# A change to a kernel

A Trainium2 kernel in Tile for eight cores. Each change is traced through the code before it is run; then its result is given, and at the end why.

## The inputs

From the reference program:

~~~python
kernel_name = 'mk_recurrent_d1_jaxref_r8_5989d0'
_drawn_inputs = setup_float32
def setup_float32(seed: int=0):
    np.random.seed(seed)
    _w = jnp.asarray
    def _L0_attn_setup():
        import jax, jax.numpy as jnp
        import numpy as np
        import math
        B, S, DM = (1, 256, 512)
        H, HKV, HD = (32, 8, 128)
        EPS = 1e-06
        NEG_INF = -1e+30
        def _alibi_slopes(n_heads: int) -> np.ndarray:
            start = 2 ** (-2 ** (-(math.log2(n_heads) - 3)))
            return np.array([start * start ** i for i in range(n_heads)], dtype=np.float32)
        def _rmsnorm(t, w):
            tf = t.astype(jnp.float32)
            inv = jax.lax.rsqrt(jnp.mean(tf * tf, axis=-1, keepdims=True) + EPS)
            return (tf * inv * w).astype(t.dtype)
        key = jax.random.key(0)
        ks = jax.random.split(key, 5)
        std = 0.02
        return {'x': jax.random.normal(ks[0], (B, S, DM), dtype=jnp.float32), 'Wq': jax.random.normal(ks[1], (H * HD, DM), dtype=jnp.float32) * std, 'Wk': jax.random.normal(ks[2], (HKV * HD, DM), dtype=jnp.float32) * std, 'Wv': jax.random.normal(ks[3], (HKV * HD, DM), dtype=jnp.float32) * std, 'Wo': jax.random.normal(ks[4], (H * HD, DM), dtype=jnp.float32).T * (std / math.sqrt(2 * 32)), 'q_norm_w': jnp.ones((HD,), dtype=jnp.float32), 'k_norm_w': jnp.ones((HD,), dtype=jnp.float32)}
    _L0_attn_in = _L0_attn_setup()
    def _L0_ffn_setup():
        import jax, jax.numpy as jnp
        import numpy as np
        ALPHA = 32
        R = 16
        SCALING = ALPHA / R
        key = jax.random.key(0)
        k1, k2, k3, k4 = jax.random.split(key, 4)
        B_, S, D = (4, 256, 512)
        H, r, O = (8, R, 512)
        x = jax.random.normal(k1, (B_, S, D), dtype=jnp.float32)
        A = jax.random.normal(k2, (H, r, D), dtype=jnp.float32) * 0.02
        Bm = jax.random.normal(k3, (H, O, r), dtype=jnp.float32) * 0.02
        Wr = jax.random.normal(k4, (H, D), dtype=jnp.float32) * 0.02
        br = jnp.zeros((H,), dtype=jnp.float32)
        return {'x': x, 'A': A, 'B': Bm, 'Wr': Wr, 'br': br}
    _L0_ffn_in = _L0_ffn_setup()
    _d = {'L0_attn_x': _L0_attn_in['x'], 'L0_attn_Wq': _L0_attn_in['Wq'], 'L0_attn_Wk': _L0_attn_in['Wk'], 'L0_attn_Wv': _L0_attn_in['Wv'], 'L0_attn_Wo': _L0_attn_in['Wo'], 'L0_attn_q_norm_w': _L0_attn_in['q_norm_w'], 'L0_attn_k_norm_w': _L0_attn_in['k_norm_w'], 'L0_ffn_A': _L0_ffn_in['A'], 'L0_ffn_B': _L0_ffn_in['B'], 'L0_ffn_Wr': _L0_ffn_in['Wr'], 'L0_ffn_br': _L0_ffn_in['br']}
    _x0 = _d['L0_attn_x']
    _d['L0_attn_x'] = jax.random.normal(jax.random.fold_in(jax.random.key(0), 1), (2, 512, 512), dtype=_x0.dtype)
    del _x0
    return _d
def setup_float32(seed=0):
    import zlib
    import numpy as np
    out = dict(_drawn_inputs(seed))
    spreads = {'L0_attn_q_norm_w': (1.0, 0.6), 'L0_attn_k_norm_w': (1.0, 0.6), 'L0_ffn_br': (0.0, 0.8)}
    factors = {'L0_attn_Wq': 8.0,
     'L0_attn_Wk': 8.0,
     'L0_attn_Wv': 8.0,
     'L0_attn_Wo': 8.0,
     'L0_ffn_A': 8.0,
     'L0_ffn_B': 8.0,
     'L0_ffn_Wr': 8.0}
    for name, (base, spread) in spreads.items():
        noise = np.random.default_rng([zlib.crc32(name.encode()), seed]).standard_normal(out[name].shape)
        drawn = base * np.exp(spread * noise) if base else spread * noise
        out[name] = jnp.asarray(drawn.astype(out[name].dtype))
    for name, factor in factors.items():
        out[name] = (out[name] * factor).astype(out[name].dtype)
    return out
def setup_inputs():
    return {k: jnp.asarray(v).astype(jnp.bfloat16) for k, v in setup_float32(0).items()}
~~~

## The kernel

This version passes the check below. Lines that stand in the diff are not repeated here, as marked.

~~~python
import ml_dtypes
import numpy as np
from concourse import mybir
import concourse.bass as bass
from concourse.libnrt import get_dma_mask_from_physical, logical_to_physical_core_id, PhysicalAddress
BF = mybir.dt.bfloat16
F32 = mybir.dt.float32
AF = mybir.ActivationFunctionType
# ... lines 9 to 15 stand in the diff
    return {
        "L0_attn_x": ("core_a", None, None),
        "L0_attn_Wq": (j, None),
        "L0_attn_Wk": (j, None),
        "L0_attn_Wv": (j, None),
        "L0_attn_Wo": (None, j),
        "L0_ffn_B": (None, j, None),
    }
def _ranks(arm):
    lg = arm.logical
    base = lg - lg % 8
    return lg % 8, [logical_to_physical_core_id(base + r, arm.node_id_4, trn_type="TRN2") for r in range(8)]
def _engines(src, dst, lo, n):
# ... lines 29 to 34 stand in the diff
    x, wq, wk, wv, wo = (ins["L0_attn_" + n] for n in ("x", "Wq", "Wk", "Wv", "Wo"))
    fa, fb, wr, br = (ins["L0_ffn_" + n] for n in ("A", "B", "Wr", "br"))
    qw, kw = ins["L0_attn_q_norm_w"], ins["L0_attn_k_norm_w"]
    pos = np.arange(P)
    rel = pos[None, :] - pos[:, None]
    tab_np = np.zeros((4, P, 2, 4, 4, P), np.float32)
    for c in range(4):
        for i in range(8):
            for d in range(4):
                dd = rel + P * d
                tab_np[c, :, i // 4, d, i % 4, :] = np.where(dd >= 0, np.exp(SHIFT - 2.0 ** (-0.25 * (8 * c + i + 1)) * dd), 0.0)
# ... lines 46 to 55 stand in the diff
        nc.sync.dma_start(out=xt[:, 0:1, :], in_=xv[:, 0:1, :])
        nc.scalar.dma_start(out=xt[:, 1:2, :], in_=xv[:, 1:2, :])
        nc.sync.dma_start(out=xt[:, 2:3, :], in_=xv[:, 2:3, :])
        nc.scalar.dma_start(out=xt[:, 3:4, :], in_=xv[:, 3:4, :])
# ... lines 60 to 81 stand in the diff
        nc.sync.dma_start(out=wrn[:], in_=wr[:, :])
        brt = cst.tile([P, 8], BF, name="brt")
        nc.sync.dma_start(out=brt[:], in_=br[:].partition_broadcast(P))
        fbn = cst.tile([P, 8, 16], BF, name="fbn")
        nc.sync.dma_start(out=fbn[:], in_=fb[:, :, :].rearrange("h o r -> o h r"))
        won = [cst.tile([P, 2, 1024], BF, name=f"won{i}") for i in range(2)]
# ... lines 88 to 280 stand in the diff
                b, j = r // 4, r % 4
                ts = []
                for o in range(4):
                    pa = PhysicalAddress.from_phys(ph[4 * b + o])
                    ts.append(bass.RemoteDMATransfer(
                        dma_engine_mask=_engines(ph[r], ph[4 * b + o], 4 * o, 4),
# ... lines 287 to 293 stand in the diff
            f1 = wrk.tile([P, P], F32, name="f1")
            nc.vector.tensor_tensor(f1[:], f0[:, 0, :], f0[:, 1, :], OP.add)
            nc.vector.tensor_tensor(f1[:], f1[:], gate[:, qb, :], OP.mult)
            fin = wrk.tile([P, P], BF, name="fin")
            nc.vector.tensor_tensor(fin[:], f1[:], xs[:, qb, :], OP.add)
            s_ga = cc.sems[4 + qb]
            for arm in tc.SwitchCoreId([ET.Pool], n=512):
                r, ph = _ranks(arm)
                b, j = r // 4, r % 4
                pa = PhysicalAddress.from_phys(ph[0])
                cc.remote_dma_fused([bass.RemoteDMATransfer(
# ... lines 305 to 326 stand in the diff
~~~

## The check

Each version is built for the chip and then run in the instruction-level simulator with its race detector on. The run must end, and the outputs must be finite and agree with the reference within bounds. A version can fail by a data race, a semaphore race, a deadlock, NaN or inf, wrong values, a read of memory that it has not written, or a refusal by the build. The simulator fills memory that was never written with NaN and refuses most reads of bytes that still belong to an earlier tile. Tile gives a tile its slot at its first write; tiles of one tag take their slots in the order in which the code first writes them, while other ready work may be reordered; a deadlock over slots is found when the kernel is built. The race detector takes semaphore waits and drains, with what follows from them, as order. Queue order serves between TensorE's matmuls and transposes, except in the row-tile case below; on another engine it does not order a compute instruction's write after an earlier compute instruction's read, whatever the distance. It also counts as data races, when nothing orders them, two engines on one PSUM bank and 32-partition quadrant, reads included; two matmuls from different row tiles of one tiling mode into one bank and quadrant; and two Pool instructions in which different Q7 cores both read or both write the same 16 partitions, the cores being counted from each operand's start partition. A wait on an engine's compute instruction covers its earlier compute instructions. Most reads of SBUF or PSUM bytes last written under another tensor's name are refused, padding included.

## Change 1, to the kernel above

~~~diff
--- before.py
+++ after.py
@@ -9,7 +9,8 @@
 OP = mybir.AluOpType
 AX = mybir.AxisListType
 ET = mybir.EngineType
-SHIFT = 31.0
+SHIFT = 13.0
+GUARD = 68.0 ** 2 / 128.0
 P = 128
 def input_shard_spec():
     j = ("core_b", "hbm")
@@ -29,6 +30,72 @@
     m = get_dma_mask_from_physical(src, dst)
     e = [k for k in range(16) if m >> k & 1]
     return sum(1 << k for k in e[lo:lo + n])
+class _Plan:
+    LAG = 0.13
+    def __init__(self, banks):
+        self.banks = banks
+        self.tasks = {}
+    def add(self, name, eng, deps=(), fn=None, take=None, give=(), ready=0.0, extra=0.0):
+        opts = eng if isinstance(eng, list) else [eng]
+        self.tasks[name] = dict(name=name, opts=opts, deps=tuple(deps), fn=fn, take=take, give=give, ready=ready, extra=extra)
+    def solve(self):
+        T = self.tasks
+        users = {n: [] for n in T}
+        for n, t in T.items():
+            for d in t["deps"]:
+                users[d].append(n)
+        rank = {}
+        def depth(n):
+            if n not in rank:
+                t = T[n]
+                rank[n] = min(c for _, c in t["opts"]) + t["extra"] + self.LAG + max([depth(u) for u in users[n]], default=0.0)
+            return rank[n]
+        for n in T:
+            depth(n)
+        givers = {}
+        for n, t in T.items():
+            for a in t["give"]:
+                givers.setdefault(a, set()).add(n)
+        slots = {b: [0.0] * k for b, k in self.banks.items()}
+        free, end, used, left, order = {}, {}, {}, set(T), []
+        while left:
+            cand = []
+            for n in left:
+                t = T[n]
+                if any(d not in end for d in t["deps"]):
+                    continue
+                base = max([end[d] + self.LAG for d in t["deps"]] + [t["ready"]])
+                if t["take"]:
+                    if not slots[t["take"]]:
+                        continue
+                    base = max(base, min(slots[t["take"]]) + self.LAG)
+                e, c = min(t["opts"], key=lambda o: max(base, free.get(o[0], 0.0)) + o[1])
+                cand.append((max(base, free.get(e, 0.0)), -rank[n], n, e, c))
+            assert cand, "no task can start: " + " ".join(sorted(left))
+            first = min(c[0] for c in cand)
+            best = min(cand)
+            same = [c for c in cand if c[3] == best[3] and c[0] <= first + 0.03]
+            start, _, n, e, c = min(same, key=lambda c: c[1])
+            t = T[n]
+            if t["take"]:
+                sl = slots[t["take"]]
+                sl.remove(min(sl))
+                used[n] = t["take"]
+            free[e] = start + c
+            end[n] = start + c + t["extra"]
+            for a in t["give"]:
+                givers[a].discard(n)
+                if not givers[a]:
+                    slots[used[a]].append(max(end[m] for m in T if a in T[m]["give"] and m in end))
+            order.append((start, len(order), n, e))
+            left.discard(n)
+        order.sort()
+        self.length = max(end.values())
+        return [(n, e) for _, _, n, e in order]
+    def issue(self):
+        for n, e in self.solve():
+            if self.tasks[n]["fn"]:
+                self.tasks[n]["fn"](e)
 def kernel(tc, ins, outs):
     nc = tc.nc
     out = outs[0]
@@ -46,10 +113,11 @@
     tab_t = nc.inline_tensor(tab_np.astype(ml_dtypes.bfloat16), name="decay")
     with (
         tc.sbuf_pool(name="cst", bufs=1) as cst,
-        tc.sbuf_pool(name="wrk", bufs=6) as wrk,
-        tc.psum_pool(name="psA", bufs=3) as psA,
-        tc.psum_pool(name="psB", bufs=3) as psB,
+        tc.sbuf_pool(name="wrk", bufs=8) as wrk,
+        tc.psum_pool(name="psR", bufs=2) as psR,
+        tc.psum_pool(name="psS", bufs=2) as psS,
         tc.psum_pool(name="psT", bufs=2) as psT,
+        tc.psum_pool(name="psV", bufs=2) as psV,
     ):
         xt = cst.tile([P, 4, 512], BF, name="xt")
         xv = x[0].rearrange("(t p) d -> p t d", p=P)
@@ -60,22 +128,21 @@
         nc.scalar.preload_act_table_set("natural_log_exp_and_others")
         wkn = cst.tile([P, 2, 512], BF, name="wkn")
         nc.sync.dma_start(out=wkn[:], in_=wk[:, :].rearrange("(g p) d -> p g d", p=P))
+        wqn = [cst.tile([P, 2, 512], BF, name=f"wqn{i}") for i in range(4)]
+        wqv = wq[:, :].rearrange("(i g p) d -> i p g d", i=4, p=P)
+        wvn = cst.tile([P, 2, 512], BF, name="wvn")
         qk_w = cst.tile([P, 2], BF, name="qk_w")
+        nc.sync.dma_start(out=wqn[0][:], in_=wqv[0])
         nc.sync.dma_start(out=qk_w[:, 0:1], in_=qw[:].rearrange("(p o) -> p o", o=1))
         nc.sync.dma_start(out=qk_w[:, 1:2], in_=kw[:].rearrange("(p o) -> p o", o=1))
-        wqn = [cst.tile([P, 2, 512], BF, name=f"wqn{i}") for i in range(4)]
-        wqv = wq[:, :].rearrange("(i g p) d -> i p g d", i=4, p=P)
-        nc.sync.dma_start(out=wqn[0][:], in_=wqv[0])
         nc.sync.dma_start(out=wqn[1][:], in_=wqv[1])
+        nc.sync.dma_start(out=wvn[:], in_=wv[:, :].rearrange("(g p) d -> p g d", p=P))
         pid = nc.sync.partition_id()
+        nc.sync.dma_start(out=wqn[2][:], in_=wqv[2])
         dtab = [cst.tile([P, 4, 4, P], BF, name=f"dtab{g}") for g in range(2)]
         tabv = tab_t[bass.ds(pid % 4, 1)].rearrange("o p g d h q -> g (o p) d h q")
-        wvn = cst.tile([P, 2, 512], BF, name="wvn")
-        nc.sync.dma_start(out=wvn[:], in_=wv[:, :].rearrange("(g p) d -> p g d", p=P))
+        nc.sync.dma_start(out=wqn[3][:], in_=wqv[3])
         nc.sync.dma_start(out=dtab[0][:], in_=tabv[0])
-        nc.sync.dma_start(out=wqn[2][:], in_=wqv[2])
-        nc.sync.dma_start(out=wqn[3][:], in_=wqv[3])
-        nc.sync.dma_start(out=dtab[1][:], in_=tabv[1])
         fan = cst.tile([P, 512], BF, name="fan")
         nc.sync.dma_start(out=fan[:], in_=fa[:, :, :].rearrange("h r d -> (h r) d"))
         wrn = cst.tile([8, 512], BF, name="wrn")
@@ -88,193 +155,311 @@
         wov = wo[:, :].rearrange("(i g p) d -> i p g d", i=2, p=P)
         for i in range(2):
             nc.sync.dma_start(out=won[i][:], in_=wov[i])
+        nc.sync.dma_start(out=dtab[1][:], in_=tabv[1])
         xs = cst.tile([P, 4, P], BF, name="xs")
         nc.sync.dma_start(out=xs[:], in_=xv[:, :, bass.ds((pid % 4) * P, P)])
+        ones = cst.tile([P, P], BF, name="ones")
+        nc.vector.memset(ones[:], 1.0)
         warm = cst.tile([P, 512], BF, name="warm")
         nc.vector.memset(warm[:], 0.0)
-        ones = cst.tile([P, P], BF, name="ones")
-        nc.vector.memset(ones[:], 1.0)
         epsq = cst.tile([P, 3], F32, name="epsq")
         nc.vector.memset(epsq[:, 0:1], 1e-6)
         nc.vector.memset(epsq[:, 1:2], 1e-5)
         nc.vector.memset(epsq[:, 2:3], P * 1e-6)
+        hot = cst.tile([P, 16], BF, name="hot")
+        nc.vector.memset(hot[:], 0.0)
+        nc.vector.memset(hot[:, 0:16:5], 1.0)
         ident = cst.tile([P, P], BF, name="ident")
         nc.gpsimd.affine_select(out=ident[:], in_=ones[:], pattern=[[1, P]], compare_op=OP.is_equal, fill=0.0, base=0, channel_multiplier=-1)
         vt = cst.tile([P, 4, 2, 129], BF, name="vt")
         nc.gpsimd.memset(vt[:, :, :, 128:129], 1.0)
         wqk = cst.tile([P, 1], F32, name="wqk")
         nc.gpsimd.tensor_tensor(wqk[:], qk_w[:, 0:1], qk_w[:, 1:2], OP.mult)
+        wab = cst.tile([P, 1], F32, name="wab")
+        gd = cst.tile([P, 2], BF, name="gd")
+        nc.gpsimd.memset(gd[:, 0:1], 1.0)
         big = cst.tile([P, 4, 2, 512], BF, name="big")
         recv = cst.tile([P, 4, 4, P], BF, name="recv")
-        for i in range(12):
-            ps = psB.tile([P, 512], F32, name="psb")
-            nc.tensor.matmul(ps[:], lhsT=ones[:], rhs=warm[:], start=True, stop=True)
+        def warm_up(n):
+            for i in range(n):
+                ps = psV.tile([P, 512], F32, name="psv")
+                nc.tensor.matmul(ps[:], lhsT=ones[:], rhs=warm[:], start=True, stop=True)
+        plan = _Plan({"R": 2, "S": 2, "V": 2, "T": 2})
+        add = plan.add
+        pool = {"R": (psR, "psr"), "S": (psS, "pss"), "V": (psV, "psv"), "T": (psT, "pst")}
+        eng = {"dve": nc.vector, "pool": nc.gpsimd}
+        bank = {}
+        def take(name, tag, shape, dt):
+            p, nm = pool[tag]
+            bank[name] = p.tile(shape, dt, name=nm)
+            return bank[name]
+        def copy(e, dst, src):
+            if e == "act":
+                nc.scalar.copy(dst, src)
+            else:
+                eng[e].tensor_copy(dst, src)
+        EV512 = [("dve", 0.35), ("act", 0.5)]
+        EV1024 = [("dve", 0.61), ("act", 0.92)]
+        EVF = [("dve", 0.61), ("act", 0.49)]
         st = cst.tile([P, 4, 6], F32, name="st")
         mv = cst.tile([P, 4, 2], F32, name="mv")
         rstd = cst.tile([P, 4], F32, name="rstd")
         xn = cst.tile([P, 4, 512], BF, name="xn")
         xnT = cst.tile([P, 4, 512], BF, name="xnT")
-        def stats(t):
-            nc.vector.bn_stats(out=st[:, t, :], in_=xt[:, t, :])
-            nc.vector.bn_aggr(out=mv[:, t, :], in_=st[:, t, :])
+        def ln(t):
             r = rstd[:, t:t + 1]
-            nc.scalar.activation(out=r, in_=mv[:, t, 1:2], func=AF.Ln, bias=epsq[:, 1:2])
-            nc.scalar.activation(out=r, in_=r, func=AF.Exp, scale=-0.5)
-        def norm(t):
-            nc.vector.tensor_scalar(xn[:, t, :], xt[:, t, :], mv[:, t, 0:1], rstd[:, t:t + 1], OP.subtract, OP.mult)
-            ps = psA.tile([P, 4, P], BF, name="ps")
-            for c in range(4):
-                nc.tensor.transpose(ps[:, c, :], xn[:, t, c * P:(c + 1) * P], ident[:])
-            nc.scalar.copy(xnT[:, :, t * P:(t + 1) * P], ps[:])
-        with tc.manual_schedule(engines={ET.Activation, ET.DVE}):
-            stats(0)
-            stats(1)
-            norm(0)
-            stats(2)
-            norm(1)
-            stats(3)
-            norm(2)
-            norm(3)
-        def transpose_rows(nat, nm, eng):
-            wt = cst.tile([P, 2, 4, P], BF, name=nm)
-            ps = psT.tile([P, 2, 4, P], BF, name="psT")
-            for g in range(2):
+            def stats(e):
+                nc.vector.bn_stats(out=st[:, t, :], in_=xt[:, t, :])
+                nc.vector.bn_aggr(out=mv[:, t, :], in_=st[:, t, :])
+            def rs(e):
+                nc.scalar.activation(out=r, in_=mv[:, t, 1:2], func=AF.Ln, bias=epsq[:, 1:2])
+                nc.scalar.activation(out=r, in_=r, func=AF.Exp, scale=-0.5)
+            def norm(e):
+                nc.vector.tensor_scalar(xn[:, t, :], xt[:, t, :], mv[:, t, 0:1], r, OP.subtract, OP.mult)
+            def tr(e):
+                ps = take(f"xT{t}", "R", [P, 4, P], BF)
                 for c in range(4):
-                    nc.tensor.transpose(ps[:, g, c, :], nat[:, g, c * P:(c + 1) * P], ident[:])
-            if eng == "v":
-                nc.vector.tensor_copy(wt[:], ps[:])
-            else:
-                nc.scalar.copy(wt[:], ps[:])
-            return wt
-        def project(wt, g):
-            ps = psA.tile([P, 512], F32, name="ps")
+                    nc.tensor.transpose(ps[:, c, :], xn[:, t, c * P:(c + 1) * P], ident[:])
+            add(f"st{t}", ("dve", 0.75), fn=stats, ready=2.4 + 0.4 * t)
+            add(f"rs{t}", ("act", 0.42), [f"st{t}"], rs)
+            add(f"xn{t}", ("dve", 0.33), [f"rs{t}"], norm)
+            add(f"xT{t}", ("pe", 0.4), [f"xn{t}"], tr, take="R")
+            add(f"xc{t}", EV512, [f"xT{t}"], lambda e: copy(e, xnT[:, :, t * P:(t + 1) * P], bank[f"xT{t}"][:]), give=[f"xT{t}"])
+        for t in range(4):
+            ln(t)
+        XC = [f"xc{t}" for t in range(4)]
+        wT = {}
+        def weight(nm, nat, ready):
+            wT[nm] = cst.tile([P, 2, 4, P], BF, name="wT" + nm)
+            def tr(e):
+                ps = take("wt" + nm, "T", [P, 2, 4, P], BF)
+                for g in range(2):
+                    for c in range(4):
+                        nc.tensor.transpose(ps[:, g, c, :], nat[:, g, c * P:(c + 1) * P], ident[:])
+            add("wt" + nm, ("pe", 0.55), [], tr, take="T", ready=ready)
+            add("we" + nm, EV1024, ["wt" + nm], lambda e: copy(e, wT[nm][:], bank["wt" + nm][:]), give=["wt" + nm])
+        weight("k", wkn, 4.4)
+        weight("q0", wqn[0], 5.2)
+        weight("q1", wqn[1], 6.0)
+        weight("v", wvn, 6.8)
+        weight("q2", wqn[2], 7.6)
+        weight("q3", wqn[3], 8.4)
+        def project(name, wt, g):
+            ps = take(name, "R", [P, 512], F32)
             for c in range(4):
                 nc.tensor.matmul(ps[:], lhsT=wt[:, g, c, :], rhs=xnT[:, c, :], start=(c == 0), stop=(c == 3))
-            return ps
         kT = cst.tile([P, 2, 512], BF, name="kT")
+        ksq = cst.tile([P, 2, 512], BF, name="ksq")
+        ksc = cst.tile([P, 8], F32, name="ksc")
+        kmn = cst.tile([P, 1], F32, name="kmn")
+        kbad = cst.tile([P, 1], BF, name="kbad")
+        flag = cst.tile([P, 1], F32, name="flag")
+        rcs = cst.tile([P, 8, 4, 1], F32, name="rcs")
+        def guard_row(e):
+            nc.vector.tensor_tensor(wab[:], wqk[:], wqk[:], OP.mult)
+            nc.vector.tensor_scalar(gd[:, 1:2], wab[:], -1.0, GUARD, OP.mult, OP.add)
+        add("gd", ("dve", 0.2), [], guard_row, ready=6.0)
+        def key(g):
+            add(f"kp{g}", ("pe", 1.07), XC + ["wek"], lambda e: project(f"kp{g}", wT["k"], g), take="R")
+            add(f"ksq{g}", ("act", 0.49), [f"kp{g}"], lambda e: nc.scalar.activation(out=ksq[:, g, :], in_=bank[f"kp{g}"][:], func=AF.Square), give=[f"kp{g}"])
+            add(f"kT{g}", ("dve", 0.66), [f"kp{g}"], lambda e: nc.vector.tensor_scalar(kT[:, g, :], bank[f"kp{g}"][:], wqk[:], None, OP.mult), give=[f"kp{g}"])
+        key(0)
+        key(1)
+        def k_sums(e):
+            pk = take("ks", "S", [P, 8, 2], F32)
+            for g in range(2):
+                for kb in range(4):
+                    nc.tensor.matmul(pk[:, 4 * g + kb, :], lhsT=ksq[:, g, kb * P:(kb + 1) * P], rhs=gd[:], start=True, stop=True)
+        def k_scale(e):
+            nc.scalar.activation(out=ksc[:], in_=bank["ks"][:, :, 0], func=AF.Ln, scale=1.0, bias=epsq[:, 2:3])
+            nc.scalar.activation(out=ksc[:], in_=ksc[:], func=AF.Exp, scale=-0.5)
+        def k_bad(e):
+            nc.vector.tensor_reduce(kmn[:], bank["ks"][:, :, 1], AX.X, OP.min)
+            nc.vector.tensor_scalar(kbad[:], kmn[:], 0.0, None, OP.is_lt)
+        def k_count(e):
+            nc.tensor.matmul(take("kc", "S", [P, 1], F32)[:], lhsT=ones[:], rhs=kbad[:], start=True, stop=True)
+        def k_flag(e):
+            nc.vector.tensor_scalar(flag[:], bank["kc"][:], 0.5, None, OP.is_lt)
+            nc.vector.tensor_scalar(ksc[:], ksc[:], flag[:], None, OP.mult)
+        add("ks", ("pe", 0.25), ["ksq0", "ksq1", "gd"], k_sums, take="S")
+        add("kl", ("act", 0.35), ["ks"], k_scale, give=["ks"])
+        add("kb", ("dve", 0.3), ["ks"], k_bad, give=["ks"])
+        add("kc", ("pe", 0.06), ["kb"], k_count, take="S")
+        add("kf", ("dve", 0.3), ["kc", "kl"], k_flag, give=["kc"])
         qT = [cst.tile([P, 4, 512], BF, name=f"qT{g}") for g in range(2)]
-        ksc = cst.tile([P, 8], F32, name="ksc")
-        wkT = transpose_rows(wkn, "wkT", "v")
-        pk = psB.tile([P, 8], F32, name="psb")
+        qraw = [cst.tile([P, 4, 512], BF, name=f"qraw{g}") for g in range(2)]
+        ivb = [cst.tile([P, 4, 512], F32, name=f"ivb{g}") for g in range(2)]
+        iv = [cst.tile([4, 512], F32, name=f"iv{g}") for g in range(2)]
+        sqs = {}
+        def query(i):
+            g, h = i // 4, i % 4
+            raw = qraw[g][:, h, :]
+            w = f"q{i // 2}"
+            def square(e):
+                sqs[i] = wrk.tile([P, 512], BF, name="sq")
+                eng[e].tensor_tensor(sqs[i][:], raw, raw, OP.mult)
+            def qsum(e):
+                ps = take(f"qm{4 * g}", "T", [P, 512], F32) if h == 0 else bank[f"qm{4 * g}"]
+                nc.tensor.matmul(ps[0:4, :], lhsT=hot[:, 4 * h:4 * h + 4], rhs=sqs[i][:], start=(h == 0), stop=(h == 3))
+            add(f"qp{i}", ("pe", 1.07), XC + ["we" + w], lambda e: project(f"qp{i}", wT[w], i % 2), take="R")
+            add(f"qc{i}", EVF, [f"qp{i}"], lambda e: copy(e, raw, bank[f"qp{i}"][:]), give=[f"qp{i}"])
+            add(f"qs{i}", [("dve", 0.35), ("pool", 1.13)], [f"qc{i}"], square)
+            add(f"qm{i}", ("pe", 0.27), [f"qs{i}"] + ([f"qm{i - 1}"] if h else []), qsum, take=None if h else "T")
+            add(f"qd{i}", ("sp", 0.75), [f"qn{g}"], lambda e: nc.sync.dma_start(out=ivb[g][:, h, :], in_=iv[g][h:h + 1, :].unsqueeze(1).to_broadcast([1, P, 512])), extra=1.7)
+            add(f"qx{i}", ("dve", 0.61), [f"qd{i}"], lambda e: nc.vector.tensor_tensor(qT[g][:, h, :], raw, ivb[g][:, h, :], OP.mult))
+        def qnorm(g):
+            def fn(e):
+                nc.scalar.activation(out=iv[g][:], in_=bank[f"qm{4 * g}"][0:4, :], func=AF.Ln, scale=1.0 / P, bias=epsq[0:4, 0:1])
+                nc.scalar.activation(out=iv[g][:], in_=iv[g][:], func=AF.Exp, scale=-0.5)
+            add(f"qn{g}", ("act", 1.15), [f"qm{4 * g + 3}"], fn, give=[f"qm{4 * g}"])
         for g in range(2):
-            ps = project(wkT, g)
-            sq = wrk.tile([P, 512], BF, name="sq")
-            nc.scalar.activation(out=sq[:], in_=ps[:], func=AF.Square)
-            nc.vector.tensor_scalar(kT[:, g, :], ps[:], wqk[:], None, OP.mult)
-            for kb in range(4):
-                nc.tensor.matmul(pk[:, 4 * g + kb:4 * g + kb + 1], lhsT=sq[:, kb * P:(kb + 1) * P], rhs=ones[:, 0:1], start=True, stop=True)
-        nc.scalar.activation(out=ksc[:], in_=pk[:], func=AF.Ln, scale=1.0, bias=epsq[:, 2:3])
-        nc.scalar.activation(out=ksc[:], in_=ksc[:], func=AF.Exp, scale=-0.5)
-        def head(wt, g, dst):
-            ps = project(wt, g)
-            sq = wrk.tile([P, 512], BF, name="sq")
-            nc.scalar.activation(out=sq[:], in_=ps[:], func=AF.Square)
-            ss = psB.tile([P, 512], F32, name="psb")
-            nc.tensor.matmul(ss[:], lhsT=ones[:], rhs=sq[:], start=True, stop=True)
-            iv = wrk.tile([P, 512], F32, name="iv")
-            nc.scalar.activation(out=iv[:], in_=ss[:], func=AF.Ln, scale=1.0 / P, bias=epsq[:, 0:1])
-            nc.scalar.activation(out=iv[:], in_=iv[:], func=AF.Exp, scale=-0.5)
-            nc.vector.tensor_tensor(dst, ps[:], iv[:], OP.mult)
-        for i in range(2):
-            w = transpose_rows(wqn[i], f"wqT{i}", "v")
-            for g in range(2):
-                head(w, g, qT[0][:, 2 * i + g, :])
-        wvT = transpose_rows(wvn, "wvT", "v")
-        for h in range(2):
-            ps = psA.tile([P, 2, 2, P], F32, name="ps")
-            for t in range(2):
-                for c in range(4):
-                    nc.tensor.matmul(ps[:, t, :, :], lhsT=xnT[:, c, (2 * h + t) * P:(2 * h + t + 1) * P], rhs=wvT[:, :, c, :], start=(c == 0), stop=(c == 3))
-            nc.vector.tensor_copy(vt[:, 2 * h:2 * h + 2, :, 0:128], ps[:])
+            for i in range(4 * g, 4 * g + 4):
+                query(i)
+            qnorm(g)
+        def value(h):
+            def fn(e):
+                ps = take(f"vp{h}", "R", [P, 2, 2, P], F32)
+                for t in range(2):
+                    for c in range(4):
+                        nc.tensor.matmul(ps[:, t, :, :], lhsT=xnT[:, c, (2 * h + t) * P:(2 * h + t + 1) * P], rhs=wT["v"][:, :, c, :], start=(c == 0), stop=(c == 3))
+            add(f"vp{h}", ("pe", 1.1), [f"xc{2 * h}", f"xc{2 * h + 1}", "wev"], fn, take="R")
+            add(f"vc{h}", EVF, [f"vp{h}"], lambda e: copy(e, vt[:, 2 * h:2 * h + 2, :, 0:128], bank[f"vp{h}"][:]), give=[f"vp{h}"])
+        value(0)
+        value(1)
         art = cst.tile([P, 4, 136], BF, name="art")
-        ps = psT.tile([P, 4, 136], BF, name="psT")
-        for c in range(4):
-            nc.tensor.transpose(ps[:, c, 0:128], fan[:, c * P:(c + 1) * P], ident[:])
-            nc.tensor.transpose(ps[:, c, 128:136], wrn[:, c * P:(c + 1) * P], ident[0:8, 0:8])
-        nc.vector.tensor_copy(art[:], ps[:])
         fbT = cst.tile([P, P], BF, name="fbT")
-        ps = psT.tile([P, P], BF, name="psT")
-        nc.tensor.transpose(ps[:], fbn[:].rearrange("p h r -> p (h r)"), ident[:])
-        nc.vector.tensor_copy(fbT[:], ps[:])
         low = cst.tile([P, 4, 136], F32, name="low")
-        for h in range(2):
-            ps = psA.tile([P, 2, 136], F32, name="ps")
-            for t in range(2):
-                for c in range(4):
-                    nc.tensor.matmul(ps[:, t, :], lhsT=xnT[:, c, (2 * h + t) * P:(2 * h + t + 1) * P], rhs=art[:, c, :], start=(c == 0), stop=(c == 3))
-            nc.vector.tensor_copy(low[:, 2 * h:2 * h + 2, :], ps[:])
-        for i in range(2, 4):
-            w = transpose_rows(wqn[i], f"wqT{i}", "v")
-            for g in range(2):
-                head(w, g, qT[1][:, 2 * (i - 2) + g, :])
-        nc.gpsimd.memset(big[:], 0.0)
-        def ffn_gate():
-            lg = cst.tile([P, 4, 8], F32, name="lg")
+        lg = cst.tile([P, 4, 8], F32, name="lg")
+        mx = cst.tile([P, 4], F32, name="mx")
+        sm = cst.tile([P, 4], F32, name="sm")
+        ls = cst.tile([P, 4, P], BF, name="ls")
+        lsT = cst.tile([P, 4, P], BF, name="lsT")
+        sg = cst.tile([P, 4, P], F32, name="sg")
+        gate = cst.tile([P, 4, P], F32, name="gate")
+        def f_w1(e):
+            ps = take("fw1", "T", [P, 4, 136], BF)
+            for c in range(4):
+                nc.tensor.transpose(ps[:, c, 0:128], fan[:, c * P:(c + 1) * P], ident[:])
+                nc.tensor.transpose(ps[:, c, 128:136], wrn[:, c * P:(c + 1) * P], ident[0:8, 0:8])
+        def f_w2(e):
+            nc.tensor.transpose(take("fw2", "T", [P, P], BF)[:], fbn[:].rearrange("p h r -> p (h r)"), ident[:])
+        def f_low(h):
+            def fn(e):
+                ps = take(f"fl{h}", "R", [P, 2, 136], F32)
+                for t in range(2):
+                    for c in range(4):
+                        nc.tensor.matmul(ps[:, t, :], lhsT=xnT[:, c, (2 * h + t) * P:(2 * h + t + 1) * P], rhs=art[:, c, :], start=(c == 0), stop=(c == 3))
+            add(f"fl{h}", ("pe", 0.6), XC + ["fw1c"], fn, take="R")
+            add(f"flc{h}", [("dve", 0.35), ("act", 0.3)], [f"fl{h}"], lambda e: copy(e, low[:, 2 * h:2 * h + 2, :], bank[f"fl{h}"][:]), give=[f"fl{h}"])
+        def f_r1(e):
             nc.vector.tensor_tensor(lg[:], low[:, :, 128:136], brt[:].unsqueeze(1).to_broadcast([P, 4, 8]), OP.add)
-            mx = cst.tile([P, 4], F32, name="mx")
             nc.vector.tensor_reduce(mx[:], lg[:], AX.X, OP.max)
             nc.vector.tensor_tensor(lg[:], lg[:], mx[:].unsqueeze(2).to_broadcast([P, 4, 8]), OP.subtract)
-            nc.scalar.activation(out=lg[:], in_=lg[:], func=AF.Exp)
-            sm = cst.tile([P, 4], F32, name="sm")
+        def f_r3(e):
             nc.vector.tensor_reduce(sm[:], lg[:], AX.X, OP.add)
             nc.vector.reciprocal(sm[:], sm[:])
             nc.vector.tensor_tensor(lg[:], lg[:], sm[:].unsqueeze(2).to_broadcast([P, 4, 8]), OP.mult)
-            ls = cst.tile([P, 4, P], BF, name="ls")
+        def f_r4(e):
             for t in range(4):
-                nc.vector.tensor_tensor(ls[:, t, :].rearrange("p (h r) -> p h r", h=8), low[:, t, 0:128].rearrange("p (h r) -> p h r", h=8), lg[:, t, :].unsqueeze(2).to_broadcast([P, 8, 16]), OP.mult)
-            ps = psT.tile([P, 4, P], BF, name="psT")
+                nc.gpsimd.tensor_tensor(ls[:, t, :].rearrange("p (h r) -> p h r", h=8), low[:, t, 0:128].rearrange("p (h r) -> p h r", h=8), lg[:, t, :].unsqueeze(2).to_broadcast([P, 8, 16]), OP.mult)
+        def f_s(e):
+            ps = take("fs", "T", [P, 4, P], BF)
             for t in range(4):
                 nc.tensor.transpose(ps[:, t, :], ls[:, t, :], ident[:])
-            lsT = cst.tile([P, 4, P], BF, name="lsT")
-            nc.vector.tensor_copy(lsT[:], ps[:])
-            ps = psA.tile([P, 4, P], F32, name="ps")
+        def f_g(e):
+            ps = take("fg", "R", [P, 4, P], F32)
             for t in range(4):
                 nc.tensor.matmul(ps[:, t, :], lhsT=lsT[:, t, :], rhs=fbT[:], start=True, stop=True)
-            sg = cst.tile([P, 4, P], F32, name="sg")
-            nc.vector.tensor_scalar(sg[:], ps[:], -16.0, 40.0, OP.mult, OP.min)
+        def f_g2(e):
             nc.scalar.activation(out=sg[:], in_=sg[:], func=AF.Exp)
             nc.scalar.activation(out=sg[:], in_=sg[:], func=AF.Ln, bias=1.0)
             nc.scalar.activation(out=sg[:], in_=sg[:], func=AF.Exp, scale=-1.0)
-            gate = cst.tile([P, 4, P], F32, name="gate")
-            nc.vector.scalar_tensor_tensor(gate[:], ps[:], 16.0, sg[:], OP.mult, OP.mult)
-            return gate
+        add("fw1", ("pe", 0.35), [], f_w1, take="T", ready=11.5)
+        add("fw1c", EV512, ["fw1"], lambda e: copy(e, art[:], bank["fw1"][:]), give=["fw1"])
+        add("fw2", ("pe", 0.07), [], f_w2, take="T", ready=12.5)
+        add("fw2c", [("dve", 0.14), ("act", 0.2)], ["fw2"], lambda e: copy(e, fbT[:], bank["fw2"][:]), give=["fw2"])
+        f_low(0)
+        f_low(1)
+        add("fr1", ("dve", 0.6), ["flc0", "flc1"], f_r1)
+        add("fr2", ("act", 0.15), ["fr1"], lambda e: nc.scalar.activation(out=lg[:], in_=lg[:], func=AF.Exp))
+        add("fr3", ("dve", 0.6), ["fr2"], f_r3)
+        add("fr4", ("pool", 1.45), ["fr3"], f_r4)
+        add("fs", ("pe", 0.27), ["fr4"], f_s, take="T")
+        add("fsc", EV512, ["fs"], lambda e: copy(e, lsT[:], bank["fs"][:]), give=["fs"])
+        add("fg", ("pe", 0.27), ["fsc", "fw2c"], f_g, take="R")
+        add("fg1", ("dve", 0.61), ["fg"], lambda e: nc.vector.tensor_scalar(sg[:], bank["fg"][:], -16.0, 40.0, OP.mult, OP.min))
+        add("fg2", ("act", 1.6), ["fg1"], f_g2)
+        add("fg3", ("dve", 0.66), ["fg2"], lambda e: nc.vector.scalar_tensor_tensor(gate[:], bank["fg"][:], 16.0, sg[:], OP.mult, OP.mult), give=["fg"])
         woT = cst.tile([P, 8, 512], BF, name="woT")
-        def wo_transpose(hh):
-            ps = psT.tile([P, 2, 4, P], BF, name="psT")
-            for h in range(2):
-                for o in range(4):
-                    col = (2 * hh + h) * P
-                    nc.tensor.transpose(ps[:, h, o, :], won[o // 2][:, o % 2, col:col + P], ident[:])
-            dst = woT[:, 2 * hh:2 * hh + 2, :]
-            src = ps[:].rearrange("p h o q -> p h (o q)")
-            nc.vector.tensor_copy(dst, src)
-        def attend(qb, g, attnT):
-            av = [psB.tile([P, 2, 129], F32, name="psb") for _ in range(2)]
+        def wo_t(hh):
+            def fn(e):
+                ps = take(f"wo{hh}", "T", [P, 2, 4, P], BF)
+                for h in range(2):
+                    for o in range(4):
+                        col = (2 * hh + h) * P
+                        nc.tensor.transpose(ps[:, h, o, :], won[o // 2][:, o % 2, col:col + P], ident[:])
+            add(f"wo{hh}", ("pe", 0.55), [], fn, take="T", ready=15.5)
+            add(f"woc{hh}", EV1024, [f"wo{hh}"], lambda e: copy(e, woT[:, 2 * hh:2 * hh + 2, :], bank[f"wo{hh}"][:].rearrange("p h o q -> p h (o q)")), give=[f"wo{hh}"])
+        for hh in range(4):
+            wo_t(hh)
+        attnT = [cst.tile([P, 8, P], BF, name=f"attnT{qb}") for qb in range(4)]
+        pes, pds, ans = {}, {}, {}
+        def tile_of(g, qb, kb):
+            u, n = f"{g}{qb}", f"{g}{qb}{kb}"
+            def sc(e):
+                ps = take("s" + n, "S", [P, 4, P], F32)
+                nc.tensor.matmul(ps[:], lhsT=kT[:, g, kb * P:(kb + 1) * P], rhs=qT[g][:, :, qb * P:(qb + 1) * P], start=True, stop=True)
+            def ex(e):
+                pes[n] = wrk.tile([P, 4, P], BF, name="pe")
+                nc.scalar.activation(out=pes[n][:], in_=bank["s" + n][:], func=AF.Exp, scale=ksc[:, 4 * g + kb:4 * g + kb + 1])
+            def mul(e):
+                pds[n] = wrk.tile([P, 4, P], BF, name="pd")
+                eng[e].tensor_tensor(pds[n][:], pes[n][:], dtab[g][:, qb - kb, :, :], OP.mult)
+            def av(i):
+                def fn(e):
+                    a = take(f"a{i}{u}0", "V", [P, 2, 129], F32) if kb == 0 else bank[f"a{i}{u}0"]
+                    for h in range(2):
+                        nc.tensor.matmul(a[:, h, :], lhsT=pds[n][:, 2 * i + h, :], rhs=vt[:, kb, g, :], start=(kb == 0 and h == 0), stop=(kb == qb and h == 1))
+                return fn
+            add("s" + n, ("pe", 0.27), [f"qx{4 * g + h}" for h in range(4)] + [f"kT{g}"], sc, take="S")
+            add("e" + n, ("act", 0.58), ["s" + n, "kf"], ex, give=["s" + n])
+            add("m" + n, [("dve", 0.35), ("pool", 1.13)], ["e" + n], mul, ready=10.5 if g == 0 else 17.0)
+            for i in range(2):
+                add(f"a{i}{n}", ("pe", 0.14), ["m" + n, "vc0", "vc1"] + ([f"a{i}{u}{kb - 1}"] if kb else []), av(i), take=None if kb else "V")
+        def unit(g, qb):
+            u = f"{g}{qb}"
+            def norm(i):
+                def fn(e):
+                    if u not in ans:
+                        ans[u] = wrk.tile([P, 4, P], BF, name="an")
+                    a = bank[f"a{i}{u}0"]
+                    rc = rcs[:, 4 * g + qb, 2 * i:2 * i + 2, :]
+                    nc.vector.reciprocal(rc, a[:, :, 128:129])
+                    nc.vector.tensor_tensor(ans[u][:, 2 * i:2 * i + 2, :], a[:, :, 0:128], rc.to_broadcast([P, 2, P]), OP.mult)
+                return fn
+            def tr(e):
+                pt = take("t" + u, "T", [P, 4, P], BF)
+                for h in range(4):
+                    nc.tensor.transpose(pt[:, h, :], ans[u][:, h, :], ident[:])
             for kb in range(qb + 1):
-                ps = psA.tile([P, 4, P], F32, name="ps")
-                nc.tensor.matmul(ps[:], lhsT=kT[:, g, kb * P:(kb + 1) * P], rhs=qT[g][:, :, qb * P:(qb + 1) * P], start=True, stop=True)
-                pe = wrk.tile([P, 4, P], BF, name="pe")
-                nc.scalar.activation(out=pe[:], in_=ps[:], func=AF.Exp, scale=ksc[:, 4 * g + kb:4 * g + kb + 1])
-                pd = wrk.tile([P, 4, P], BF, name="pd")
-                (nc.gpsimd if qb == 3 and kb % 2 == 0 else nc.vector).tensor_tensor(pd[:], pe[:], dtab[g][:, qb - kb, :, :], OP.mult)
-                for h in range(4):
-                    nc.tensor.matmul(av[h // 2][:, h % 2, :], lhsT=pd[:, h, :], rhs=vt[:, kb, g, :], start=(kb == 0 and h % 2 == 0), stop=(kb == qb and h % 2 == 1))
-            an = wrk.tile([P, 4, P], BF, name="an")
-            rc = wrk.tile([P, 4, 1], F32, name="rc")
+                tile_of(g, qb, kb)
             for i in range(2):
-                nc.vector.reciprocal(rc[:, 2 * i:2 * i + 2, :], av[i][:, :, 128:129])
-                nc.vector.tensor_tensor(an[:, 2 * i:2 * i + 2, :], av[i][:, :, 0:128], rc[:, 2 * i:2 * i + 2, :].to_broadcast([P, 2, P]), OP.mult)
-            pt = psT.tile([P, 4, P], BF, name="psT")
-            for h in range(4):
-                nc.tensor.transpose(pt[:, h, :], an[:, h, :], ident[:])
-            nc.scalar.copy(attnT[:, 4 * g:4 * g + 4, :], pt[:])
-        def out_project(qb, attnT):
-            po = psA.tile([P, 512], F32, name="ps")
+                add(f"n{i}{u}", ("dve", 0.48), [f"a{i}{u}{qb}"], norm(i), give=[f"a{i}{u}0"])
+            add("t" + u, ("pe", 0.27), ["n0" + u, "n1" + u], tr, take="T")
+            add("c" + u, EV512, ["t" + u], lambda e: copy(e, attnT[qb][:, 4 * g:4 * g + 4, :], bank["t" + u][:]), give=["t" + u])
+        for g in range(2):
+            for qb in (3, 2, 1, 0):
+                unit(g, qb)
+        def o_proj(qb):
+            po = take(f"o{qb}", "R", [P, 512], F32)
             for h in range(8):
-                nc.tensor.matmul(po[:], lhsT=attnT[:, h, :], rhs=woT[:, h, :], start=(h == 0), stop=(h == 7))
+                nc.tensor.matmul(po[:], lhsT=attnT[qb][:, h, :], rhs=woT[:, h, :], start=(h == 0), stop=(h == 7))
+        def evac(qb):
             part = wrk.tile([P, 512], BF, name="part")
-            nc.scalar.copy(part[:], po[:])
+            nc.scalar.copy(part[:], bank[f"o{qb}"][:])
             return part
+        for qb in (3, 2):
+            add(f"o{qb}", ("pe", 2.1), ["c0%d" % qb, "c1%d" % qb] + [f"woc{i}" for i in range(4)], lambda e, qb=qb: o_proj(qb), take="R")
         def scatter(cc, qb, part):
             for arm in tc.SwitchCoreId([ET.Pool], n=512):
                 r, ph = _ranks(arm)
@@ -287,7 +472,7 @@
                         srcs=[part[:, o * P:(o + 1) * P]],
                         dsts=[bass.Dst(recv[:, qb, j, :], rid=pa.rid, pnc=pa.pnc, write_sem=cc.sems[qb].sem)]))
                 cc.remote_dma_fused(ts)
-        def gather(cc, qb, gate):
+        def gather(cc, qb):
             cc.wait_inc(cc.sems[qb], 16, acquire=[recv[:, qb, :, :]])
             f0 = wrk.tile([P, 2, P], F32, name="f0")
             nc.vector.tensor_tensor(f0[:], recv[:, qb, 0:2, :], recv[:, qb, 2:4, :], OP.add)
@@ -305,22 +490,22 @@
                     dma_engine_mask=_engines(ph[r], ph[0], 0, 8),
                     srcs=[fin[:]],
                     dsts=[bass.Dst(big[:, qb, b, j * P:(j + 1) * P], rid=pa.rid, pnc=pa.pnc, write_sem=s_ga.sem)])])
-            for arm in tc.SwitchCoreId([ET.Pool], n=512):
+            for arm in tc.SwitchCoreId([ET.Pool, ET.SP], n=512):
                 if arm.logical % 8 == 0:
                     cc.wait_inc(s_ga, 64, acquire=[big[:, qb, :, :]])
-            nc.sync.dma_start(out=out[:, qb * P:(qb + 1) * P, :].rearrange("b p d -> p b d"), in_=big[:, qb, :, :])
+                    nc.sync.dma_start(out=out[:, qb * P:(qb + 1) * P, :].rearrange("b p d -> p b d"), in_=big[:, qb, :, :])
+        ALL = {ET.Activation, ET.DVE, ET.PE, ET.Pool, ET.SP}
+        with tc.manual_schedule(engines=ALL):
+            warm_up(6)
+            plan.issue()
         with tc.collective(replica_groups=[list(range(8))], shared_outs=[recv[:], big[:]], sems=8) as cc:
-            parts = {}
-            for qb in (3, 2, 1, 0):
-                attnT = wrk.tile([P, 8, P], BF, name="attnT")
-                for g in range(2):
-                    attend(qb, g, attnT)
-                if qb == 3:
-                    gate = ffn_gate()
-                    for hh in range(4):
-                        wo_transpose(hh)
-                part = out_project(qb, attnT)
-                scatter(cc, qb, part)
-                if qb < 3:
-                    gather(cc, qb + 1, gate)
-            gather(cc, 0, gate)
+            scatter(cc, 3, evac(3))
+            scatter(cc, 2, evac(2))
+            o_proj(1)
+            gather(cc, 3)
+            scatter(cc, 1, evac(1))
+            o_proj(0)
+            gather(cc, 2)
+            scatter(cc, 0, evac(0))
+            gather(cc, 1)
+            gather(cc, 0)
~~~

### Trace

1. The diff, in order.
 - SHIFT goes from 31 to 13, and GUARD = 68²/128 = 36.125 is new.
 - `_Plan` is a Python list scheduler that fixes emission order.
 - Pools: `wrk` gets 8 bufs, and PSUM becomes psR/psS/psT/psV with 2 bufs each.
 - Load DMAs on SP are reordered, and `dtab[1]` goes behind the `won` loads.
 - `hot`, `wab` and `gd` are new, and `memset(big)` is removed.
 - LN, projections, keys, queries, values, FFN, Wo, attention and o3/o2 become plan tasks under `manual_schedule`.
 - Queries take their norm as a [4,512] row, broadcast by `qd` DMAs into `ivb`.
 - A key guard (`kb`, `kc`, `kf`) multiplies `ksc` by a flag.
 - In `gather` the output DMA moves inside the core-0 arm, with SP added to the switch.

2. PSUM and SBUF space. Four pools of 2 give 8 banks. The largest tile is [P,2,4,P] BF = 2048 B, one bank; [P,2,129] F32 is 1032 B. SBUF: the `cst` items sum to about 137 KiB (`ivb` 16, `wT` 12, `qraw`, `qT`, `attnT`, `woT`, `big`, `won`, `wqn`, `dtab` 8 each, `iv` 4, the rest small). `wrk` is 8 × 6.75 = 54 KiB. About 191 of 208 KiB is used, so it fits.

3. Numbers: can SHIFT or the guard spoil values? `gd[:,1]` = 36.125 − w², so a key is bad only if its k²-weighted mean of w² exceeds 36.125. w is a product of two exp(0.6·n), so w² averages near exp(1.44) ≈ 4.2 and the weighted mean over 128 entries stays well below 36. The flag is 1. At the bound, exp(68+13) = 1.5e35 fits fp32 and bf16. The diagonal entry exp(13) keeps each denominator above zero, since a score of −68 still gives about 1e-24. SHIFT cancels in the ratio. Closed.

4. Query norms: does `hot` select row h? Ones stand at columns 0, 5, 10 and 15. Slice 4h:4h+4 holds column 5h, which is local column h. h=0 starts, clearing the written bits of the bank and writing all four rows; h=1..3 add zeros to the other rows; h=3 stops. `qn` reads rows 0:4 with bias `epsq[0:4,0:1]`, so `iv` is written in full before `qd` reads row h. The source AP is partition h with a step-0 dim of 128 and then 512; the Trainium skill's DMA page lets a source repeat, and partitions come from dim 0. Element counts match, 65536 on both sides, though the shapes [128,512] and [1,128,512] differ. No printed line shows a builder rule against that; a small risk remains.

5. Key sums: `ks` is [P,8,2], eight matmuls each with start=True. Does a later start spoil an earlier column? The Trainium skill's PSUM page says first_mm clears bits, not data, and nothing accumulates afterwards. ACT reads column 0 (`kl`) and DVE reads column 1 (`kb`) of one bank. Do these collide? They go through one tile, and Tile serialises two engines on one bank of one tensor. The same holds for `ksq` and `kT` on `kp`. `kf` writes `ksc` after `kl`, and every `e` is emitted after `kf`. Closed.

6. Attention groups: a0 and a1 lie in separate banks. Start comes at kb=0, h=0 only, so h=1 finds cleared bits and overwrites; stop comes at kb=qb, h=1. For qb=3 that is 8 matmuls per bank. Every `vt` column has a writer: Pool for 128, `vc` for 0:128. Bank names agree, since task `a{i}{u}0` is the kb=0 task.

7. Can the plan or the slots deadlock? A taker starts after the giver's end plus LAG, so sorted emission puts releases first.
 - T: `qm0` holds one slot over qp0..3 while `wtq1` needs the other. `qm4` needs `weq2`, which follows `wtq1` by readiness (7.6 against 6.0). Later `qm4` holds one slot and `wtq3` uses the other.
 - S: `kc` needs a slot before any `e` can release `s`. `kc` follows the keys, while `s` needs `qx0..3` behind a DMA of about 2.5 µs, so `kc` comes first.
 - R: o3 and o2 never give in the plan, but they come after both heads' groups, and `fg` starts long before. `evac(3)` and `evac(2)` free the slots before `o_proj(1)` and `o_proj(0)`.
 - V: `n0` needs only the a0 chain, so no cross hold arises.

8. `wrk` tags are not modelled by the plan: can `pe` or `pd` (8 slots, 20 tiles) lock? `m` frees `pe`; a0 and a1 free `pd`. By rank, group 0 runs 030, then 031/020, 032/021, 033/022, so seven `pd` tiles cover the units holding or awaiting V, and `n` of unit 03 outranks the `m` of units 01 and 00. Group 1 scores follow `qx4..7`, by the plan's costs past `ready=17.0`, so `e` does not run ahead of `m`. `sq` has 8 tiles and `an` 8, exactly their slots. No cycle is found, though the estimate is by hand.

9. Pool operands: `f_r4`, squares and products read and write SBUF only, all from partition 0, so each Q7 core stays on its own partitions. `kbad` and `flag` are on DVE, and the PSUM reads on DVE or ACT. Legal.

10. Removed `memset(big)`: who writes `big` before the read? On core 0, b=r//4 and j=r%4 over eight senders fill [2,512] of each qb, with 8 senders × 8 engines = 64 increments, the awaited value. `acquire` names that slice, and the DMA on SP follows inside the same arm, ordered by Tile. `recv` likewise has no local write among the printed lines and is a shared output. On the other cores nothing reads `big` now.

11. Do other cores' outputs matter? Formerly they wrote zeros, which could not match the reference on those cores, so the result must come from core 0. The exact output specification is left out. `part` and `fin` have 8 slots for 4 uses, so no reuse arises while remote sends are in flight.

12. Weighing: no certain fault was found. The riskiest new access is the output DMA of `big` without the memset; `cc.wait_inc(s_ga, 64, acquire=[big[:, qb, :, :]])` in the same arm closes it. Left over are the DMA with unequal ranks, the SP instruction inside the switch, and slot cycles. The forecast is a pass with moderate confidence.

Verdict before the run: it passes the check (chance of passing: 69 in 100).

### Result

The version deadlocked.

~~~text
concourse.bass_interp.DeadlockException: Deadlock detected!
Tile pd_645 (needed by I-646, InstTensorTensor from kernel.py::417) is waiting for a slot of tag 'pd' (without tag= or offset=, a tile's tag is its name) of pool 'wrk' (bufs=8); all of that tag's slots are held by pd_575, pd_584, pd_599, pd_608, pd_619, pd_625, pd_631, pd_639.
If the tiles on a line above must be live at the same time, raise bufs= for their tag or give some of them another tag.
Core 0, ins I-654, InstTensorTensor from kernel.py::417 deadlocked waiting for instruction I-646, InstTensorTensor from kernel.py::417 to start in instruction I-654
Core 0, ins I-657, InstMatmult from kernel.py::422 deadlocked waiting for instruction I-654, InstTensorTensor from kernel.py::417 to complete in instruction I-657
Core 0, ins I-658, InstMatmult from kernel.py::422 deadlocked waiting for instruction I-654, InstTensorTensor from kernel.py::417 to complete in instruction I-658
Core 0, ins I-658, InstMatmult from kernel.py::422 deadlocked waiting for instruction I-657, InstMatmult from kernel.py::422 to start in instruction I-658
Core 0, ins I-660, InstTensorTensor from kernel.py::417 deadlocked waiting for instruction I-654, InstTensorTensor from kernel.py::417 to start in instruction I-660
Core 0, ins I-662, InstMatmult from kernel.py::411 deadlocked waiting for instruction I-658, InstMatmult from kernel.py::422 to start in instruction I-662
Core 0, ins I-664, InstActivation from kernel.py::414 deadlocked waiting for instruction I-662, InstMatmult from kernel.py::411 to complete in instruction I-664
Core 0, ins I-665, InstMatmult from kernel.py::422 deadlocked waiting for instruction I-662, InstMatmult from kernel.py::411 to start in instruction I-665
Core 0, ins I-666, InstMatmult from kernel.py::422 deadlocked waiting for instruction I-660, InstTensorTe
~~~

## Trying a fix

The message says I-646 at line 417, the product in `mul`, needs a ninth live `pd` tile, `pd_645`; eight from `pd_575` to `pd_639` hold `bufs=8`. I-654, another product, waits for I-646 to start; the `av` matmuls I-657 and I-658 wait for I-654 or each other. A `pd` slot is freed only by its tile's a0 and a1 matmuls, so those that would free one likely stand later on PE; the message is cut. `_Plan` counts only PSUM banks and lets 20 products run ahead while two V banks hold `a0` and `a1`. Step 8's hand estimate missed this. The `pe` tag has the same unmodelled limit. A repair must give all 20 tiles room. Separate 20 `pd` tiles would cost 12 KiB; multiplying in place in 20 `pe` tiles costs 4 KiB and covers both tags.

~~~diff
--- before.py
+++ after.py
@@ -404,5 +404,5 @@
             wo_t(hh)
         attnT = [cst.tile([P, 8, P], BF, name=f"attnT{qb}") for qb in range(4)]
-        pes, pds, ans = {}, {}, {}
+        pes, ans = {}, {}
         def tile_of(g, qb, kb):
             u, n = f"{g}{qb}", f"{g}{qb}{kb}"
@@ -411,14 +411,13 @@
                 nc.tensor.matmul(ps[:], lhsT=kT[:, g, kb * P:(kb + 1) * P], rhs=qT[g][:, :, qb * P:(qb + 1) * P], start=True, stop=True)
             def ex(e):
-                pes[n] = wrk.tile([P, 4, P], BF, name="pe")
+                pes[n] = cst.tile([P, 4, P], BF, name="pe" + n)
                 nc.scalar.activation(out=pes[n][:], in_=bank["s" + n][:], func=AF.Exp, scale=ksc[:, 4 * g + kb:4 * g + kb + 1])
             def mul(e):
-                pds[n] = wrk.tile([P, 4, P], BF, name="pd")
-                eng[e].tensor_tensor(pds[n][:], pes[n][:], dtab[g][:, qb - kb, :, :], OP.mult)
+                eng[e].tensor_tensor(pes[n][:], pes[n][:], dtab[g][:, qb - kb, :, :], OP.mult)
             def av(i):
                 def fn(e):
                     a = take(f"a{i}{u}0", "V", [P, 2, 129], F32) if kb == 0 else bank[f"a{i}{u}0"]
                     for h in range(2):
-                        nc.tensor.matmul(a[:, h, :], lhsT=pds[n][:, 2 * i + h, :], rhs=vt[:, kb, g, :], start=(kb == 0 and h == 0), stop=(kb == qb and h == 1))
+                        nc.tensor.matmul(a[:, h, :], lhsT=pes[n][:, 2 * i + h, :], rhs=vt[:, kb, g, :], start=(kb == 0 and h == 0), stop=(kb == qb and h == 1))
                 return fn
             add("s" + n, ("pe", 0.27), [f"qx{4 * g + h}" for h in range(4)] + [f"kT{g}"], sc, take="S")
~~~

Each of the 20 score tiles now has its own name in `cst`, so neither `ex` nor `mul` waits for a slot; `sq` and `an` have eight tiles for eight slots. `wrk` loses 16 KiB and `cst` gains 20, about 195 of 208 KiB. The in-place product rounds as before. The PSUM slots follow the plan's order. What the deadlock may have hidden is the collective part: SP in the core switch and the output DMA in its arm. Chance of passing: 77 in 100.

The patched version passed the check.

The run confirms that the deadlock is gone and that nothing behind it fails the check; the patched version was not run on a chip. The patch cures the fault: neither the exponential nor the product waits for an SBUF slot. It gives up 4 KiB and the separate product tile. The run does not show that `pe` would have locked too. "I-657 and I-658 wait for I-654 or each other" is wrong in part: I-658 waits for I-657, not the reverse. "A repair must give all 20 tiles room" is too strict: an order in which the matmuls that free a `pd` slot come before the product that needs it would also do, for instance with `pd` and `pe` counted in `_Plan`.

## Why change 1 failed

The rule that decides comes from the message: a tile waits for a free slot of its tag, and its first write waits with it. An emission order pinned on every engine, as by `manual_schedule` here, is safe only if, for each write that finds all of its tag's slots held, the readers that free at least one of them do not wait, directly or behind other work in their engine's queue, for that write. The starting kernel wrote each product directly followed by its matmuls, so products did not pile up in its emission order.

On a chip. The build stops while the instructions are being ordered, so no program exists and nothing reaches a chip.

The trace in hindsight. Step 8 found the place and closed it wrongly: "so seven `pd` tiles cover the units holding or awaiting V, and `n` of unit 03 outranks the `m` of units 01 and 00". It assumed that rank keeps low products back. The code uses rank only among candidates on the chosen engine near the earliest start: `best = min(cand)` and `c[0] <= first + 0.03`. A product whose `e` is done can therefore go to an idle DVE or Pool before a higher-ranked task that is not ready.

Group 0 alone has ten products, more than eight slots, and `add("m" + n, ...)` lists no `V` dependency. Counting ten against eight, with no term for `pd` in `slots`, would have shown that nothing in the plan keeps the live tiles within eight. The step admitted that its order was an estimate, yet reported that no cycle was found.

Step 7's argument that releases precede takes holds only for the tags `_Plan` models. Step 12 left "slot cycles" as a residue without pursuing them. Its other two residues, the DMA with unequal ranks and the SP instruction inside the switch, stand unchanged in the patched version, which passed.

To carry over. When a change fixes emission order with its own scheduler, list every tile tag that the scheduler does not model, and compare its slots with the number of tiles that can be written before their readers may run. A priority that only breaks near-ties does not bound that number.
